# A change to a kernel

A Trainium2 kernel in raw Bass. Each change is traced through the code before it is run; then its result is given, and at the end why.

## The kernel

This version passes the check below. Parts that the changes do not touch are left out, as marked.

~~~python
import concourse.bass as bass
from concourse import mybir
from contextlib import ExitStack
def adaln_moe_two_layers(
    nc: bass.Bass,
    x: bass.AP,
    subj: bass.AP,
    lang: bass.AP,
    c0_w: bass.AP,
    c0_b: bass.AP,
    f0_router: bass.AP,
    f0_gate_up: bass.AP,
# ... lines 13 to 31 left out
    out: bass.AP,
):
# ... lines 34 to 39 stand in the diff
    ds = bass.ds
    P = 128
    T, H = x.shape
    B = subj.shape[1]
    S = T // B
    NSUB = c0_w.shape[0]
    E0, _, F0x2 = f0_gate_up.shape
    F0 = F0x2 // 2
    C0 = F0 // P
    NLANG = c1_b2.shape[0]
    A = c1_w1.shape[1] // NLANG
    E1, _, F1 = f1_w1.shape
    C1 = F1 // P
    TOP_K = 2
    CAP = min(max(4, -(-TOP_K * 5 * T // (4 * E1))), T)
# ... lines 55 to 58 left out
    NT = T // P
    G = 4
    NG = NT // G
    GB = G * P // S
    GP = G * P
    QB = P // S
    NBLK = NT + E0 - 1
    NBLKP = -(-NBLK // 4) * 4
    U = 2
    UP = U * P
    GPE = CAP // UP
    NQ = E1 * GPE
# ... lines 71 to 73 left out
    HID = NLANG * A
    NCH = -(-HID // P)
    TAIL = HID - (NCH - 1) * P
    LASTK = TAIL + NLANG
    KROWS = [P] * (NCH - 1) + [LASTK]
    assert CAP % UP == 0 and TAIL % 32 == 0 and NG % 2 == 0 and E1 % 2 == 0 and GPE % 2 == 1
    rows0 = nc.dram_tensor("rows0", (NBLKP * P, ROW), fp32).ap()
    back0 = nc.dram_tensor("back0", (T, H), fp32).ap()
    rows1 = nc.dram_tensor("rows1", (E1 * CAP, ROW), fp32).ap()
    back1 = nc.dram_tensor("back1", (TOP_K * T, H), fp32).ap()
    x_g = x.rearrange("(g i p) h -> g p i h", p=P, i=G)
    out_g = out.rearrange("(g i p) h -> g p i h", p=P, i=G)
    back0_g = back0.rearrange("(g i p) h -> g p i h", p=P, i=G)
# ... lines 87 to 90 left out
    with ctx:
        def sb(name, shape, dt=fp32):
            return ctx.enter_context(nc.sbuf_tensor(name, shape, dt))
        def sem(name):
            return ctx.enter_context(nc.semaphore(name))
        acc = sb("acc", [P, NT, H])
        featT = sb("featT", [P, T])
        disp = sb("disp", [P, NT, ROW])
        c0w = sb("c0w", [P, NSUB * H])
        w_gu = sb("w_gu", [P, E0 * F0x2])
        w_dn = sb("w_dn", [P, E0 * C0 * H])
        shg = sb("shg", [P, F0])
        shu = sb("shu", [P, F0])
        shd = sb("shd", [P, C0, H])
        rt0 = sb("rt0", [P, E0])
        rt1 = sb("rt1", [P, E1])
# ... lines 107 to 113 stand in the diff
        sw2 = sb("sw2", [P, C1, H])
# ... lines 115 to 125 stand in the diff
        GX = 4 * F1
        grp_x = [w_gu[:, GX + k * U * ROW:GX + (k + 1) * U * ROW].rearrange("p (u r) -> p u r", r=ROW)
                 for k in range(NX)]
# ... lines 129 to 134 stand in the diff
        blk_y = [sb(f"blk_y{s}", [P, H]) for s in range(4)]
        blk_i = [sb(f"blk_i{s}", [P, 1], i32) for s in range(4)]
# ... lines 137 to 143 left out
        ident = sb("ident", [P, P])
# ... lines 145 to 147 left out
        subjI = sb("subjI", [NSUB, B], i32)
        langI = sb("langI", [NLANG, B], i32)
# ... lines 150 to 157 stand in the diff
        c0bT = sb("c0bT", [P, B])
        gamT = sb("gamT", [P, B])
        betT = sb("betT", [P, B])
        RT = NT // 4
# ... lines 162 to 170 left out
        before = sb("before", [P, E1], bf16)
# ... lines 172 to 184 left out
        padF = sb("padF", [P, E0])
        endE = sb("endE", [P, E0])
        ones_f = sb("ones_f", [P, E0])
# ... lines 188 to 195 stand in the diff
        rstd = [sb(f"rstd{k}", [P, G]) for k in range(2)]
        nmr = [sb(f"nmr{k}", [P, G]) for k in range(2)]
        epsc = sb("epsc", [P, 1])
        PS = [ctx.enter_context(nc.psum_tensor(f"PS{i}", [P, 512], fp32)) for i in range(8)]
        x_ld = [sem(f"x_ld{g}") for g in range(NG)]
        ld_small = sem("ld_small")
        ld_c0w = sem("ld_c0w")
        ld_tab = sem("ld_tab")
# ... lines 204 to 206 left out
        ld_l1 = sem("ld_l1")
        zero0 = sem("zero0")
        zero1 = sem("zero1")
        poolk = sem("poolk")
        dch = sem("dch")
        dve_ready = sem("dve_ready")
        pe_tab = sem("pe_tab")
# ... lines 214 to 230 left out
        blocks0 = sem("blocks0")
# ... lines 232 to 249 left out
        e_ix = sem("e_ix")
        y0_ld = [sem(f"y0_ld{k}") for k in range(4)]
# ... lines 252 to 257 stand in the diff
        b_var = sem("b_var")
        b_std = sem("b_std")
# ... lines 260 to 278 left out
        s_dn = sem("s_dn")
        s_ac = sem("s_ac")
# ... lines 281 to 288 stand in the diff
        q_oc = sem("q_oc")
        q_ix = sem("q_ix")
# ... lines 291 to 296 left out
        mm = nc.tensor.matmul
        def at(ap, i):
            return ap[i] if isinstance(i, int) else ap[ds(i, 1)].squeeze(0)
        def tile(buf, i):
# ... lines 301 to 310 stand in the diff
            for g in range(1, NG):
                sp.dma_start(acc[:, g * G:(g + 1) * G, :], x_g[g]).then_inc(x_ld[g], 16)
# ... lines 313 to 319 stand in the diff
                             zrow[:, 0:zw]).then_inc(zero0, 16)
            sp.dma_start(w_gu[:, :].rearrange("p (e f) -> p e f", e=E0),
# ... lines 322 to 330 left out
            sp.wait_ge(dve_ready, 1)
            sp.dma_start(a_w1[:, 0:HID], c1_w1).then_inc(ld_l1, 16)
            for c in range(NCH - 1):
                sp.dma_start(a_w2[:, c, :], c1_w2[c * P:(c + 1) * P, :]).then_inc(ld_l1, 16)
                sp.dma_start(a_b1[:, c:c + 1], c1_b1[c * P:(c + 1) * P, :]).then_inc(ld_l1, 16)
            c = NCH - 1
            sp.dma_start(a_w2[0:TAIL, c, :], c1_w2[c * P:HID, :]).then_inc(ld_l1, 16)
            sp.dma_start(a_w2[TAIL:LASTK, c, :], c1_b2).then_inc(ld_l1, 16)
            sp.dma_start(a_b1[0:TAIL, c:c + 1], c1_b1[c * P:HID, :]).then_inc(ld_l1, 16)
            sp.dma_start(sw1[:, :], f1_sh_w1).then_inc(ld_l1, 16)
            sp.dma_start(sw2[:, :, :], f1_sh_w2.rearrange("(c p) h -> p c h", p=P)).then_inc(ld_l1, 16)
            sp.dma_start(sb1[:, :], f1_sh_b1).then_inc(ld_l1, 16)
            sp.dma_start(sb2[:, :], f1_sh_b2.partition_broadcast(P)).then_inc(ld_l1, 16)
            def load_block(j, s, first=False):
# ... lines 345 to 347 left out
                sp.dma_start(blk_x[s][:, :], at(rows0_b, j)).then_inc(bx_ld[s], 16)
# ... lines 349 to 351 left out
            with sp.Fori(0, NBLKP // 4 - 1) as it:
                for s in range(4):
                    load_block(it * 4 + (4 + s), s)
            for s in range(4):
                sp.wait_ge(by_st[s], 16 * (NBLKP // 4))
# ... lines 357 to 377 stand in the diff
            for m in range(NX):
                load_group(m, m, first=True)
# ... lines 380 to 389 stand in the diff
                sp.wait_ge(gy_st[k], 16 * U * (NQ // 2))
            for g in range(NG):
                for k in range(TOP_K):
                    sp.dma_start(back[k][g], back1_g[k, g]).then_inc(fy_ld[g], 16)
            for g in range(NG):
                sp.wait_ge(f_ac, g + 1)
                sp.dma_start(out_g[g], acc[:, g * G:(g + 1) * G, :]).then_inc(o_st, 16)
            sp.wait_ge(o_st, 16 * NG)
# ... lines 398 to 412 stand in the diff
            gp.memset(rst1[:, :].rearrange("p (e i) -> p e i", i=RT)[:, :, 0:1], 0.0).then_inc(poolk, 1)
            gp.iota(rowI[:, :], pattern=[[1, 1]], base=0, channel_multiplier=1).then_inc(poolk, 1)
            gp.iota(codes[:, :], pattern=[[-P, NT]], base=FAR, channel_multiplier=-1,
                    allow_small_or_imprecise_dtypes=True).then_inc(poolk, 1)
            gp.iota(revE[:, :], pattern=[[-1, E0]], base=E0, channel_multiplier=0,
                    allow_small_or_imprecise_dtypes=True).then_inc(poolk, 1)
            gp.iota(baseE[:, :], pattern=[[CAP, E1]], base=-DROP, channel_multiplier=0,
                    allow_small_or_imprecise_dtypes=True).then_inc(poolk, 1)
            gp.iota(jrow[:, :], pattern=[[P, NBLKP]], base=0, channel_multiplier=0,
# ... lines 422 to 428 stand in the diff
            pool.wait_ge(poolk, 19)
            gp.tensor_copy(disp[:, :, H:ROW], codes[:, :].unsqueeze(2)).then_inc(codes0, 1)
            pool.wait_ge(zero0, 16 * (NBLKP // 4))
# ... lines 432 to 440 left out
            with pool.Fori(0, NBLKP // 4) as it:
                for s in range(4):
                    pool.wait_ge(e_oc, it * 4 + (s + 1))
# ... lines 444 to 477 left out
        def _(eng):
            sc = nc.scalar
            def cp(dst, src):
                return sc.activation(dst, src, ACT.Copy)
# ... lines 482 to 505 left out
            for n in range(NG):
                for c in range(C0):
                    eng.wait_ge(pe_gu, 2 * C0 * n + 2 * c + 1)
                    if n >= 1:
                        eng.wait_ge(act_done, C0 * (n - 1) + c + 1)
# ... lines 511 to 515 left out
            def copy_xT(j, k):
                eng.wait_ge(e_xt, j + 1)
                cp(blk_xT[k][:, :], PS[5 + k][:, 0:P]).then_inc(e_xc, 1)
            def silu(j, k):
                eng.wait_ge(e_gu, j + 1)
                sc.activation(blk_s[k][:, :], PS[k][:, 0:F0], ACT.Silu).then_inc(e_sl, 1)
            def copy_aT(j, k):
                eng.wait_ge(e_ta, j + 1)
                cp(blk_aT[k][:, :], PS[2 + k][:, 0:F0]).then_inc(e_at, 1)
# ... lines 525 to 536 left out
            for j in range(NBLKP - 4, NBLKP):
                act_stage(j, j % 2, last=j == NBLKP - 1)
            copy_aT(NBLKP - 1, (NBLKP - 1) % 2)
# ... lines 540 to 546 stand in the diff
                   PS[6][:, :].rearrange("p (i h) -> p i h", h=H)).then_inc(b_tk, 1)
            def shared1_silu(n):
                for c in range(C1):
                    eng.wait_ge(s_gu, C1 * n + c + 1)
                    eng.wait_ge(b_w2, NG)
                    if n >= 2:
                        eng.wait_ge(s_dn, n - 1)
# ... lines 554 to 556 left out
            for n in range(NG + 2):
                if n + 1 < NG:
                    copy_x1(n + 1)
                if n < NG:
                    for c in range(NCH):
                        eng.wait_ge(b_w1, NCH * n + c + 1)
                        if n >= 2:
                            eng.wait_ge(b_w2, n - 1)
                        sc.activation(act[n % 2][0:KROWS[c], c, :], PS[1 + c][0:KROWS[c], :], ACT.Relu,
                                      bias=a_b1[0:KROWS[c], c:c + 1]).then_inc(b_rl, 1)
                if 1 <= n < NG + 1:
                    k = (n - 1) % 2
                    eng.wait_ge(b_var, n)
# ... lines 570 to 572 left out
                if 1 <= n < NG + 1:
                    eng.wait_ge(b_nb, n)
# ... lines 575 to 580 left out
            eng.wait_ge(ex_in, 1)
            sc.activation(t1[:, 0:NT * E1], t1[:, 0:NT * E1], ACT.Exp).then_inc(ex_out, 1)
            eng.preload_act_table(ACT.Silu)
            for n in range(1, NG):
# ... lines 585 to 608 stand in the diff
                    ins = sc.activation(back[1][g][:, i, :], back[1][g][:, i, :], ACT.Copy,
                                        scale=wk[:, 1, g * G + i:g * G + i + 1])
                ins.then_inc(f_sc, 1)
        @block.vector
        def _(dve):
            v = nc.vector
            chain = [0]
            def link(ins):
                chain[0] += 1
                ins.then_inc(dch, 1)
# ... lines 619 to 625 stand in the diff
            dve.wait_ge(poolk, 19)
            link(v.tensor_copy(rowF[:, :], rowI[:, :]))
            link(v.tensor_scalar(other[:, :], colL[:, :], rowF[0:NLANG, :], -BIG, ALU.not_equal, ALU.mult))
            dve.wait_ge(ld_tab, 16 * 7)
# ... lines 630 to 632 left out
            v.engine_nop().then_inc(dve_ready, 1)
            dve.wait_ge(pe_tab, 1)
# ... lines 635 to 650 left out
            for n in range(NG + 1):
                if n >= 1:
                    m = n - 1
                    dve.wait_ge(pe_ht, n)
                    v.tensor_tensor(featT[:, m * GP:n * GP].rearrange("p (b s) -> p b s", s=S),
                                    PS[5][:, :].rearrange("p (b s) -> p b s", s=S),
                                    bc(c0bT[:, m * GB:n * GB].unsqueeze(2), [P, GB, S]),
                                    ALU.add).then_inc(hT_done, 1)
# ... lines 659 to 663 left out
                if n >= 1:
                    dve.wait_ge(pe_l, n)
                    v.tensor_copy(lg[:, m * G * E0:n * G * E0], PS[6][:, 0:G * E0]).then_inc(lg_done, 1)
# ... lines 667 to 669 left out
            def glu0(n):
                for c in range(C0):
                    dve.wait_ge(sil_done, C0 * n + c + 1)
                    dve.wait_ge(pe_gu, 2 * C0 * n + 2 * c + 2)
                    if n >= 2:
                        dve.wait_ge(pe_dn, n - 1)
                    v.tensor_tensor(act[n % 2][:, c, :], PS[2 * c + 1][:, :], sil[:, c, :],
                                    ALU.mult).then_inc(act_done, 1)
            def add0(n):
                dve.wait_ge(pe_dn, n + 1)
                a = acc[:, n * G:(n + 1) * G, :]
                v.tensor_tensor(a, a, PS[4][:, :].rearrange("p (i h) -> p i h", h=H), ALU.add).then_inc(acc0, 1)
# ... lines 682 to 694 left out
            link(v.tensor_tensor(t3[:, :], t3[:, :], mask[:, :], ALU.mult))
            link(v.tensor_reduce(slotF[:, 0, :], by_t(t3[:, :], NT), AX.X, ALU.add))
            v.tensor_copy(slot[:, 0, :], slotF[:, 0, :]).then_inc(slots0, 1)
# ... lines 698 to 705 stand in the diff
                add0(n - 1)
            def index(j, s, turn, first=False):
                dve.wait_ge(bx_ld[s], turn * 16 + 16)
                if not first:
                    dve.wait_ge(by_st[s], turn * 16)
                v.tensor_scalar(blk_i[s][:, :], blk_x[s][:, H:ROW], -1.0, float(FAR), ALU.mult,
                                ALU.add).then_inc(e_ix, 1)
            def glu(j, k):
                dve.wait_ge(e_sl, j + 1)
                v.tensor_tensor(blk_a[k][:, :], PS[k][:, F0:F0x2], blk_s[k][:, :], ALU.mult).then_inc(e_ac, 1)
# ... lines 716 to 728 left out
            for j in range(NBLKP - 2, NBLKP):
                result(j, j % 4)
            dve.wait_ge(acc0, NG)
# ... lines 732 to 738 stand in the diff
                cols = slice(k * WE + i0 * E1, k * WE + (i0 + n) * E1)
                link(v.scalar_tensor_tensor(out=keep[:, cols], in0=pos, scalar=float(CAP), in1=mask[:, cols],
                                            op0=ALU.is_lt, op1=ALU.mult))
# ... lines 742 to 747 left out
                v.tensor_scalar(slot[:, k, i0:i0 + n], slotF[:, k, i0:i0 + n], float(DROP), None,
                                ALU.add).then_inc(slots1, 1)
            def first_choices(r):
                cols = slice(r * RT * E1, (r + 1) * RT * E1)
# ... lines 752 to 754 left out
            def first_slots(r):
# ... lines 756 to 758 left out
                    link(v.tensor_copy(before[:, :], last))
# ... lines 760 to 768 stand in the diff
                    first_slots((n - 3) * G // RT - 1)
                if 1 <= n < NG + 1:
# ... lines 771 to 773 left out
                    dve.wait_ge(x1_done, n)
# ... lines 775 to 784 left out
                if 2 <= n < NG + 2:
# ... lines 786 to 790 left out
                    v.tensor_tensor(f3, f3, bc(betT[:, g * GB:(g + 1) * GB].unsqueeze(2), [P, GB, S]),
                                    ALU.add).then_inc(b_xn, 1)
                if 1 <= n < NG + 1:
                    dve.wait_ge(b_std, n)
                    link(v.reciprocal(rstd[k][:, :], rstd[k][:, :]))
                    v.scalar_tensor_tensor(out=nmr[k][:, :], in0=mv[:, :, 0], scalar=-1.0, in1=rstd[k][:, :],
                                           op0=ALU.mult, op1=ALU.mult).then_inc(b_nb, 1)
# ... lines 798 to 811 left out
            v.tensor_tensor(te(t1[:, 0:WE], E1), te(lg[:, 0:WE], E1), bc(m1[:, :].unsqueeze(2), L3),
                            ALU.subtract).then_inc(ex_in, 1)
# ... lines 814 to 843 left out
            def q_index(k, turn):
# ... lines 845 to 870 stand in the diff
                    t = g * G + i
                    ins = v.scalar_tensor_tensor(out=acc[:, t, :], in0=back[0][g][:, i, :], scalar=wk[:, 0, t:t + 1],
                                                 in1=acc[:, t, :], op0=ALU.mult, op1=ALU.add)
                link(ins)
                dve.wait_ge(f_sc, g + 1)
                a = acc[:, g * G:(g + 1) * G, :]
                v.tensor_tensor(a, a, back[1][g], ALU.add).then_inc(f_ac, 1)
        @block.tensor
# ... lines 879 to 890 stand in the diff
                    pe.wait_ge(xT_done, n)
# ... lines 892 to 898 stand in the diff
                if n >= 1:
# ... lines 900 to 908 left out
                if n < NG:
# ... lines 910 to 912 left out
                    _, offs = nc.values_load_multi_w_load_instructions(
                        w0off[0:1, n * GB:(n + 1) * GB], engines=(mybir.EngineType.PE,), min_val=0,
                        max_val=(NSUB - 1) * H, skip_runtime_bounds_check_because="subjects are under NSUB")
# ... lines 916 to 957 left out
            mm(PS[5][:, :], ones_b[:, :], seen[:, :], start=False, stop=True).then_inc(pe_rank0, 1)
# ... lines 959 to 962 left out
            def x_tr(j, s, turn, k):
                pe.wait_ge(bx_ld[s], turn * 16 + 16)
                tr(PS[5 + k][:, 0:P], blk_x[s][:, 0:H]).then_inc(e_xt, 1)
            def gate_up(j, k, off):
                pe.wait_ge(e_xc, j + 1)
                mm(PS[k][:, :], blk_xT[k][:, :], w_gu[:, ds(off, F0x2)], start=True, stop=True).then_inc(e_gu, 1)
            def a_tr(j, k):
                pe.wait_ge(e_ac, j + 1)
                for c in range(C0):
                    last = tr(tile(PS[2 + k], c), tile(blk_a[k], c))
                last.then_inc(e_ta, 1)
            def down(j, k, off, first=False):
                pe.wait_ge(e_at, j + 1)
                if not first:
                    pe.wait_ge(e_oc, j - 1)
                for c in range(C0):
# ... lines 979 to 1029 stand in the diff
            WE = NT * E1
            def rank1(r):
                cols = slice(r * RT * E1, (r + 1) * RT * E1)
# ... lines 1033 to 1041 left out
            def shared1_up(n):
                for c in range(C1):
                    if n >= 1:
# ... lines 1045 to 1067 stand in the diff
                    rank1((n - 3) * G // RT - 1)
                if 1 <= n < NG + 1:
                    m = n - 1
                    pe.wait_ge(b_rl, NCH * n)
# ... lines 1072 to 1101 left out
            def shared1_down(n):
                pe.wait_ge(s_sl, C1 * (n + 1))
                if n >= 1:
                    pe.wait_ge(s_ac, n)
                for i in range(G):
                    for c in range(C1):
                        last = mm(tile(PS[4], i), tile(act[n % 2][:, c, :], i), sw2[:, c, :],
                                  start=c == 0, stop=c == C1 - 1)
                last.then_inc(s_dn, 1)
            shared1_down(0)
# ... lines 1112 to 1123 stand in the diff
            shared1_down(NG - 1)
            def q_tr(k, turn):
                pe.wait_ge(gx_ld[k], turn * 16 + 16)
                for u in range(U):
                    last = tr(tile(PS[0], u), grp_x[k][:, u, 0:H])
# ... lines 1129 to 1136 stand in the diff
                pe.wait_ge(q_sl, q * C1 + C1)
                if not first:
                    pe.wait_ge(q_oc, q - 1)
                for u in range(U):
                    for c in range(C1):
                        last = mm(PS[5 + k][:, u * P:(u + 1) * P], act[k][:, c, u * P:(u + 1) * P],
# ... lines 1143 to 1166 stand in the diff
def kernel(**inputs):
    import numpy as np
# ... lines 1169 to 1175 left out
    nl, _, na = lw1.shape
# ... lines 1177 to 1213 left out
~~~

## The check

Each version is built for the chip and then run in the instruction-level simulator with its race detector on. The run must end, and the outputs must be finite and agree with the reference within bounds. A version can fail by a data race, a semaphore race, a deadlock, NaN or inf, wrong values, a read of memory that it has not written, or a refusal by the build. The simulator fills memory that was never written with NaN and refuses most reads of bytes that still belong to an earlier tile. The race detector takes semaphore waits and drains, with what follows from them, as order. Queue order serves between TensorE's matmuls and transposes, except in the row-tile case below; on another engine it does not order a compute instruction's write after an earlier compute instruction's read, whatever the distance. It also counts as data races, when nothing orders them, two engines on one PSUM bank and 32-partition quadrant, reads included; two matmuls from different row tiles of one tiling mode into one bank and quadrant; and two Pool instructions in which different Q7 cores both read or both write the same 16 partitions, the cores being counted from each operand's start partition. A wait on an engine's compute instruction covers its earlier compute instructions. Most reads of SBUF or PSUM bytes last written under another tensor's name are refused, padding included.

## Change 1, to the kernel above

~~~diff
--- before.py
+++ after.py
@@ -34,6 +34,7 @@
     fp32 = mybir.dt.float32
     bf16 = mybir.dt.bfloat16
     i32 = mybir.dt.int32
+    fp32r = mybir.dt.float32r
     ALU = mybir.AluOpType
     ACT = mybir.ActivationFunctionType
     AX = mybir.AxisListType
@@ -107,7 +108,9 @@
         c0bs = sb("c0bs", [NSUB, H])
         gam = sb("gam", [NLANG, H])
         bet = sb("bet", [NLANG, H])
-        a_w1 = sb("a_w1", [P, (NCH - 1) * P + LASTK])
+        a_w1 = sb("a_w1", [P, NCH * P])
+        a_w1h = sb("a_w1h", [P, NCH * P], fp32r)
+        a_w1l = sb("a_w1l", [P, NCH * P], fp32r)
         a_w2 = sb("a_w2", [P, NCH, H])
         a_b1 = sb("a_b1", [P, NCH])
         sw1 = sb("sw1", [P, F1])
@@ -115,11 +118,13 @@
         sb1 = sb("sb1", [P, C1])
         sb2 = sb("sb2", [P, H])
         xT = [sb(f"xT{k}", [P, GP]) for k in range(2)]
+        xh = [sb(f"xh{k}", [P, GP], fp32r) for k in range(2)]
+        xl = [sb(f"xl{k}", [P, GP], fp32r) for k in range(2)]
         condS = sb("condS", [P, G, H])
         act = [sb(f"act{k}", [P, C1, GP]) for k in range(2)]
         sil = sb("sil", [P, C0, GP])
-        y0g = [sb(f"y0g{k}", [P, G, H]) for k in range(4)]
-        nrm = [sb(f"nrm{k}", [P, G, H]) for k in range(2)]
+        y0g = [w_dn[:, k * GP:(k + 1) * GP].rearrange("p (i h) -> p i h", h=H) for k in range(4)]
+        nrm = [c0w[:, k * GP:(k + 1) * GP].rearrange("p (i h) -> p i h", h=H) for k in range(2)]
         w1r = [w_gu[:, k * F1:(k + 1) * F1] for k in range(2)]
         w2r = [w_gu[:, (2 + k) * F1:(3 + k) * F1].rearrange("p (c h) -> p c h", c=C1) for k in range(2)]
         NX = GPE
@@ -129,6 +134,8 @@
         FX = GX + NX * U * ROW
         back = [[a[:, o + g * GP:o + (g + 1) * GP].rearrange("p (i h) -> p i h", h=H) for g in range(NG)]
                 for a, o in ((w_dn, 0), (w_gu, FX))]
+        w1h = [sb(f"w1h{k}", [P, F1], fp32r) for k in range(2)]
+        w1l = [sb(f"w1l{k}", [P, F1], fp32r) for k in range(2)]
         b1r = [sb(f"b1r{k}", [P, C1]) for k in range(2)]
         b2r = [sb(f"b2r{k}", [P, H]) for k in range(2)]
         blk_x = [sb(f"blk_x{s}", [P, ROW]) for s in range(4)]
@@ -150,8 +157,8 @@
         w0off = sb("w0off", [1, B], i32)
         rowI = sb("rowI", [P, 1], i32)
         rowF = sb("rowF", [P, 1])
-        colL = sb("colL", [NLANG, HID + NLANG])
-        other = sb("other", [NLANG, HID + NLANG], bf16)
+        colL = sb("colL", [NLANG, NCH * P])
+        other = sb("other", [NLANG, NCH * P], bf16)
         hot0 = sb("hot0", [NSUB, B])
         hot1 = sb("hot1", [NLANG, B])
         hot1b = sb("hot1b", [NLANG, B], bf16)
@@ -188,8 +195,7 @@
         jrow = sb("jrow", [1, NBLKP])
         cmpj = sb("cmpj", [1, NBLKP, E0 - 1])
         bexp = sb("bexp", [1, NBLKP])
-        guo = sb("guo", [1, NBLKP], i32)
-        dno = sb("dno", [1, NBLKP], i32)
+        w_at = sb("w_at", [1, NBLKP + 2, 2], i32)
         cnt1 = sb("cnt1", [P, E1])
         bn6 = sb("bn6", [P, G, 6])
         mv = sb("mv", [P, G, 2])
@@ -252,6 +258,8 @@
         x1_done = sem("x1_done")
         b_xt = sem("b_xt")
         b_xc = sem("b_xc")
+        b_xl = sem("b_xl")
+        b_ws = sem("b_ws")
         b_w1 = sem("b_w1")
         b_rl = sem("b_rl")
         b_w2 = sem("b_w2")
@@ -281,8 +289,11 @@
         gx_ld = [sem(f"gx_ld{k}") for k in range(NX)]
         gy_st = [sem(f"gy_st{k}") for k in range(2)]
         w_ld = [sem(f"w_ld{k}") for k in range(2)]
+        wb_ld = [sem(f"wb_ld{k}") for k in range(2)]
         q_xt = sem("q_xt")
         q_xc = sem("q_xc")
+        q_xl = sem("q_xl")
+        w_sp = sem("w_sp")
         q_gu = sem("q_gu")
         q_sl = sem("q_sl")
         q_dn = sem("q_dn")
@@ -301,10 +312,10 @@
             return buf[:, i * P:(i + 1) * P]
         @block.sync
         def _(sp):
+            sp.dma_start(acc[:, 0:G, :], x_g[0]).then_inc(x_ld[0], 16)
             sp.dma_start(w0off[:, :], subj).then_inc(ld_small, 16)
             sp.dma_start(subjI[:, :], subj.partition_broadcast(NSUB)).then_inc(ld_tab, 16)
             sp.dma_start(langI[:, :], lang.partition_broadcast(NLANG)).then_inc(ld_tab, 16)
-            sp.dma_start(acc[:, 0:G, :], x_g[0]).then_inc(x_ld[0], 16)
             for dst, src in ((c0bs[:, :], c0_b), (gam[:, :], c1_gamma), (bet[:, :], c1_beta),
                              (rt0[:, :], f0_router), (rt1[:, :], f1_router)):
                 sp.dma_start(dst, src).then_inc(ld_tab, 16)
@@ -313,7 +324,7 @@
             sp.dma_start(shg[:, :], f0_sh_gate).then_inc(ld_sh0, 16)
             sp.dma_start(shu[:, :], f0_sh_up).then_inc(ld_sh0, 16)
             sp.dma_start(shd[:, :, :], f0_sh_down.rearrange("(c p) h -> p c h", p=P)).then_inc(ld_sh0, 16)
-            sp.wait_ge(poolk, 1)
+            sp.wait_ge(poolk, 3)
             zw = ROW * 4
             for r in range(0, NBLKP * P, P * 4):
                 sp.dma_start(rows0[r:r + P * 4, :].rearrange("(p a) r -> p (a r)", p=P),
@@ -357,21 +368,25 @@
             for g in range(NG):
                 if g >= 4:
                     sp.wait_ge(x1_done, g - 3)
-                sp.dma_start(y0g[g % 4][:, :, :], back0_g[g]).then_inc(y0_ld[g % 4], 16)
-            def load_weights(e, k, free_at=None):
+                sp.dma_start(y0g[g % 4], back0_g[g]).then_inc(y0_ld[g % 4], 16)
+            def load_weights(e, k, split=None):
+                if split is not None:
+                    sp.wait_ge(w_sp, split)
+                sp.dma_start(w1r[k], at(f1_w1, e)).then_inc(w_ld[k], 16)
+            def load_rest(e, k, free_at=None):
                 if free_at is not None:
                     sp.wait_ge(q_oc, free_at)
-                sp.dma_start(w1r[k], at(f1_w1, e)).then_inc(w_ld[k], 16)
-                sp.dma_start(w2r[k], at(f1_w2, e).rearrange("(c p) h -> p c h", p=P)).then_inc(w_ld[k], 16)
-                sp.dma_start(b1r[k][:, :], at(f1_b1, e)).then_inc(w_ld[k], 16)
-                sp.dma_start(b2r[k][:, :], f1_b2[ds(e, 1), :].partition_broadcast(P)).then_inc(w_ld[k], 16)
+                sp.dma_start(w2r[k], at(f1_w2, e).rearrange("(c p) h -> p c h", p=P)).then_inc(wb_ld[k], 16)
+                sp.dma_start(b1r[k][:, :], at(f1_b1, e)).then_inc(wb_ld[k], 16)
+                sp.dma_start(b2r[k][:, :], f1_b2[ds(e, 1), :].partition_broadcast(P)).then_inc(wb_ld[k], 16)
             def load_group(m, k, first=False):
                 if not first:
                     sp.wait_ge(q_xt, m - (NX - 1))
                     sp.wait_ge(q_ix, m - (NX - 1))
                 sp.dma_start(grp_x[k], at(rows1_q, m)).then_inc(gx_ld[k], 16)
-            load_weights(0, 0)
-            load_weights(1, 1)
+            for e in range(2):
+                load_weights(e, e)
+                load_rest(e, e)
             for k in range(TOP_K):
                 for h in range(2):
                     sp.wait_ge(sc1[k][h], 16 * (NT // 2))
@@ -380,10 +395,13 @@
             with sp.Fori(0, E1 // 2 - 1) as it:
                 for u in range(2 * GPE):
                     load_group(it * (2 * GPE) + (NX + u), u % NX)
+                    if u == 0:
+                        load_weights(it * 2 + 2, 0, it * 2 + 1)
                     if u == GPE:
-                        load_weights(it * 2 + 2, 0, it * (2 * GPE) + GPE)
+                        load_rest(it * 2 + 2, 0, it * (2 * GPE) + GPE)
+                        load_weights(it * 2 + 3, 1, it * 2 + 2)
                     if u == 2 * GPE - 1:
-                        load_weights(it * 2 + 3, 1, it * (2 * GPE) + 2 * GPE)
+                        load_rest(it * 2 + 3, 1, it * (2 * GPE) + 2 * GPE)
             for m in range(NX + (E1 // 2 - 1) * 2 * GPE, NQ):
                 load_group(m, m % NX)
             for k in range(2):
@@ -398,15 +416,16 @@
         @block.gpsimd
         def _(pool):
             gp = nc.gpsimd
+            gp.memset(ident[:, :], 0.0).then_inc(poolk, 1)
+            pool.wait_ge(poolk, 1)
+            gp.affine_select(out=ident[:, :], in_=ident[:, :], compare_op=ALU.not_equal, fill=1.0,
+                             base=0, pattern=[[-1, P]], channel_multiplier=1).then_inc(poolk, 1)
             gp.memset(zrow[:, :], 0.0).then_inc(poolk, 1)
-            gp.memset(ident[:, :], 0.0).then_inc(poolk, 1)
             gp.memset(tri[:, :], -1.0).then_inc(poolk, 1)
             gp.memset(ones_b[:, :], 1.0).then_inc(poolk, 1)
             gp.memset(rst[:, :], 1.0).then_inc(poolk, 1)
             gp.memset(rst1[:, :], 1.0).then_inc(poolk, 1)
-            pool.wait_ge(poolk, 6)
-            gp.affine_select(out=ident[:, :], in_=ident[:, :], compare_op=ALU.not_equal, fill=1.0,
-                             base=0, pattern=[[-1, P]], channel_multiplier=1).then_inc(poolk, 1)
+            pool.wait_ge(poolk, 7)
             gp.affine_select(out=tri[:, :], in_=tri[:, :], compare_op=ALU.is_ge, fill=0.0,
                              base=0, pattern=[[-1, P]], channel_multiplier=1).then_inc(poolk, 1)
             gp.memset(rst[:, :].rearrange("p (e i) -> p e i", i=NT)[:, :, 0:1], 0.0).then_inc(poolk, 1)
@@ -422,7 +441,7 @@
                     allow_small_or_imprecise_dtypes=True).then_inc(poolk, 1)
             gp.iota(colL[:, 0:HID], pattern=[[1, NLANG], [0, A]], base=0, channel_multiplier=0,
                     allow_small_or_imprecise_dtypes=True).then_inc(poolk, 1)
-            gp.iota(colL[:, HID:HID + NLANG], pattern=[[1, NLANG]], base=0, channel_multiplier=0,
+            gp.iota(colL[:, HID:NCH * P], pattern=[[1, NCH * P - HID]], base=0, channel_multiplier=0,
                     allow_small_or_imprecise_dtypes=True).then_inc(poolk, 1)
             gp.memset(ones_f[:, :], 1.0).then_inc(poolk, 1)
             gp.memset(epsc[:, :], LN_EPS).then_inc(poolk, 1)
@@ -540,7 +559,7 @@
             eng.wait_ge(ld_l1, 16 * (2 * (NCH - 1) + 8))
             def copy_x1(n):
                 eng.wait_ge(b_xt, n + 1)
-                cp(xT[n % 2][:, :], PS[0][:, :]).then_inc(b_xc, 1)
+                cp(xh[n % 2][:, :], PS[0][:, :]).then_inc(b_xc, 1)
             def copy_rows(m):
                 eng.wait_ge(b_bt, m + 1)
                 cp(disp[:, m * G:(m + 1) * G, 0:H],
@@ -585,24 +604,27 @@
                 shared1_silu(n)
             def q_copy(q, q_slot):
                 eng.wait_ge(q_xt, q + 1)
-                cp(xT[q_slot][:, 0:UP], PS[0][:, 0:UP]).then_inc(q_xc, 1)
-            def q_silu(q, k, e):
+                cp(xh[q_slot][:, 0:UP], PS[0][:, 0:UP]).then_inc(q_xc, 1)
+            def q_silu(q, k, e, biases=None):
+                if biases is not None:
+                    eng.wait_ge(wb_ld[e], biases)
                 for c in range(C1):
                     if c % 2 == 0:
                         eng.wait_ge(q_gu, q * (C1 // 2) + (c // 2 + 1))
                     sc.activation(act[k][:, c, 0:UP], PS[1 + k * (C1 // 2) + c // 2][:, (c % 2) * UP:(c % 2 + 1) * UP],
                                   ACT.Silu, bias=b1r[e][:, c:c + 1]).then_inc(q_sl, 1)
-            def q_stage(q, k, e, last=False):
+            def q_stage(q, b, it48=0, last=False):
                 if not last:
-                    q_copy(q + 1, 1 - k)
-                q_silu(q, k, e)
+                    q_copy(q + 1, (b + 1) % 2)
+                q_silu(q, b % 2, b // GPE % 2,
+                       it48 + (b // (2 * GPE) + 1) * 48 if b % GPE == 0 else None)
             q_copy(0, 0)
-            q_stage(0, 0, 0)
+            q_stage(0, 0)
             with eng.Fori(0, E1 // 2 - 1) as it:
                 for u in range(2 * GPE):
-                    q_stage(it * (2 * GPE) + (1 + u), (1 + u) % 2, (1 + u) // GPE % 2)
+                    q_stage(it * (2 * GPE) + (1 + u), 1 + u, it * 48)
             for q in range(1 + (E1 // 2 - 1) * 2 * GPE, NQ):
-                q_stage(q, q % 2, q // GPE % 2, last=q == NQ - 1)
+                q_stage(q, q, last=q == NQ - 1)
             for g in range(NG):
                 eng.wait_ge(fy_ld[g], 16 * TOP_K)
                 for i in range(G):
@@ -619,7 +641,8 @@
                 dve.wait_ge(dch, chain[0])
             def bc(ap, shape):
                 return ap.to_broadcast(shape)
-            v.memset(a_w1[:, HID:(NCH - 1) * P + LASTK], 0.0)
+            v.memset(a_w1[:, HID:NCH * P], 0.0)
+            link(v.memset(w_at[:, :, :], 0))
             v.memset(a_b1[TAIL:LASTK, NCH - 1:NCH], 1.0).then_inc(dve_ready, 1)
             dve.wait_ge(ld_small, 16)
             link(v.tensor_scalar(w0off[:, :], w0off[:, :], float(H), None, ALU.mult))
@@ -698,8 +721,8 @@
             link(v.tensor_tensor(cmpj[:, :, :], bc(jrow[:, :].unsqueeze(2), [1, NBLKP, E0 - 1]),
                                  bc(endE[0:1, 0:E0 - 1].unsqueeze(1), [1, NBLKP, E0 - 1]), ALU.is_ge))
             link(v.tensor_reduce(bexp[:, :], cmpj[:, :, :], AX.X, ALU.add))
-            v.tensor_scalar(guo[:, :], bexp[:, :], float(F0x2), None, ALU.mult)
-            v.tensor_scalar(dno[:, :], bexp[:, :], float(C0 * H), None, ALU.mult).then_inc(blocks0, 1)
+            v.tensor_scalar(w_at[:, 0:NBLKP, 0], bexp[:, :], float(F0x2), None, ALU.mult)
+            v.tensor_scalar(w_at[:, 2:NBLKP + 2, 1], bexp[:, :], float(C0 * H), None, ALU.mult).then_inc(blocks0, 1)
             for n in range(1, NG + 1):
                 if n < NG:
                     glu0(n)
@@ -732,7 +755,7 @@
             def residual(n):
                 dve.wait_ge(y0_ld[n % 4], 16 * (n // 4 + 1))
                 a = acc[:, n * G:(n + 1) * G, :]
-                v.tensor_tensor(a, a, y0g[n % 4][:, :, :], ALU.add).then_inc(x1_done, 1)
+                v.tensor_tensor(a, a, y0g[n % 4], ALU.add).then_inc(x1_done, 1)
             WE = NT * E1
             L3 = [P, NT, E1]
             def choice_slots(k, i0, n, pos):
@@ -760,9 +783,21 @@
                 else:
                     link(v.tensor_tensor(before[:, :], before[:, :], last, ALU.add))
                 choice_slots(0, r * RT, RT, PS[7][:, WE:WE + RT * E1])
+            def x1_low(n):
+                dve.wait_ge(b_xc, n + 1)
+                if n >= 2:
+                    dve.wait_ge(b_w1, NCH * (n - 1))
+                v.tensor_tensor(xl[n % 2][:, :], PS[0][:, :], xh[n % 2][:, :].bitcast(fp32),
+                                ALU.subtract).then_inc(b_xl, 1)
+            dve.wait_ge(ld_l1, 16 * (2 * (NCH - 1) + 8))
+            link(v.tensor_copy(a_w1h[:, :], a_w1[:, :]))
+            v.tensor_tensor(a_w1l[:, :], a_w1[:, :], a_w1h[:, :].bitcast(fp32), ALU.subtract).then_inc(b_ws, 1)
             residual(0)
+            x1_low(0)
             residual(1)
             for n in range(NG + 3):
+                if n + 1 < NG:
+                    x1_low(n + 1)
                 if n + 2 < NG:
                     residual(n + 2)
                 if (n - 3) * G % RT == 0 and n > 3:
@@ -845,26 +880,41 @@
                 dve.wait_ge(gx_ld[k], turn * 16 + 16)
                 v.tensor_scalar(grp_i[k][:, :], grp_x[k][:, :, H], -1.0, float(FAR), ALU.mult,
                                 ALU.add).then_inc(q_ix, 1)
+            def q_low(q, k):
+                dve.wait_ge(q_xc, q + 1)
+                v.tensor_tensor(xl[k][:, 0:UP], PS[0][:, 0:UP], xh[k][:, 0:UP].bitcast(fp32),
+                                ALU.subtract).then_inc(q_xl, 1)
+            def split_weights(k, loaded):
+                dve.wait_ge(w_ld[k], loaded)
+                link(v.tensor_copy(w1h[k][:, :], w1r[k]))
+                v.tensor_tensor(w1l[k][:, :], w1r[k], w1h[k][:, :].bitcast(fp32), ALU.subtract).then_inc(w_sp, 1)
             def q_result(q, k, e, turn=None):
                 dve.wait_ge(q_dn, q + 1)
                 if turn is not None:
                     dve.wait_ge(gy_st[k], turn * (16 * U))
                 v.tensor_tensor(grp_y[k][:, :, :], PS[5 + k][:, 0:UP].rearrange("p (u h) -> p u h", h=H),
                                 bc(b2r[e][:, :].unsqueeze(1), [P, U, H]), ALU.add).then_inc(q_oc, 1)
+            def q_stage(q, b, it1=0, it2=0, itg=0):
+                if not (isinstance(q, int) and q + 2 >= NQ):
+                    q_index((b + 2) % NX, it2 + (b + 2) // NX)
+                    q_low(q + 2, b % 2)
+                q_result(q, b % 2, b // GPE % 2, itg + b // 2 if b >= 2 else None)
+                if b % (2 * GPE) == 1:
+                    split_weights(1, 16 * (it1 + b // (2 * GPE) + 1))
+                if b % (2 * GPE) == GPE + 1 and not (isinstance(q, int) and q + GPE >= NQ):
+                    split_weights(0, 16 * (it1 + b // (2 * GPE) + 2))
+            split_weights(0, 16)
             q_index(0, 0)
             q_index(1, 0)
+            q_low(0, 0)
+            q_low(1, 1)
             for q in range(2):
-                q_index(q + 2, 0)
-                q_result(q, q, 0)
+                q_stage(q, q)
             with dve.Fori(0, E1 // 2 - 1) as it:
                 for u in range(2 * GPE):
-                    b = 2 + u
-                    q_index((b + 2) % NX, it * 2 + (b + 2) // NX)
-                    q_result(it * (2 * GPE) + b, b % 2, b // GPE % 2, it * GPE + b // 2)
+                    q_stage(it * (2 * GPE) + (2 + u), 2 + u, it, it * 2, it * GPE)
             for q in range(2 + (E1 // 2 - 1) * 2 * GPE, NQ):
-                if q + 2 < NQ:
-                    q_index((q + 2) % NX, (q + 2) // NX)
-                q_result(q, q % 2, q // GPE % 2, q // 2)
+                q_stage(q, q)
             for g in range(NG):
                 dve.wait_ge(fy_ld[g], 16 * TOP_K)
                 for i in range(G):
@@ -879,12 +929,6 @@
         def _(pe):
             def tr(dst, src, k=P):
                 return nc.tensor.transpose(dst, src, ident[0:k, 0:k])
-            pe.wait_ge(dve_ready, 2)
-            pe.wait_ge(ld_tab, 16 * 7)
-            pe.wait_ge(poolk, 19)
-            mm(PS[6][:, 0:B], c0bs[:, :], hot0[:, :], start=True, stop=True)
-            mm(PS[6][:, B:2 * B], gam[:, :], hot1[:, :], start=True, stop=True)
-            mm(PS[6][:, 2 * B:3 * B], bet[:, :], hot1[:, :], start=True, stop=True).then_inc(pe_tab, 1)
             def x_in(n):
                 pe.wait_ge(x_ld[n], 16)
                 if n >= 1:
@@ -892,7 +936,14 @@
                 for i in range(G):
                     last = tr(tile(PS[0], i), acc[:, n * G + i, :])
                 last.then_inc(pe_xt, 1)
+            pe.wait_ge(poolk, 2)
             x_in(0)
+            pe.wait_ge(dve_ready, 2)
+            pe.wait_ge(ld_tab, 16 * 7)
+            pe.wait_ge(poolk, 19)
+            mm(PS[6][:, 0:B], c0bs[:, :], hot0[:, :], start=True, stop=True)
+            mm(PS[6][:, B:2 * B], gam[:, :], hot1[:, :], start=True, stop=True)
+            mm(PS[6][:, 2 * B:3 * B], bet[:, :], hot1[:, :], start=True, stop=True).then_inc(pe_tab, 1)
             for n in range(NG + 1):
                 if n + 1 < NG:
                     x_in(n + 1)
@@ -979,51 +1030,46 @@
                     last = mm(PS[4 if k == 0 else 7][:, 0:H], blk_aT[k][:, c * P:(c + 1) * P],
                               w_dn[:, ds(off + c * H, H)], start=c == 0, stop=c == C0 - 1)
                 last.then_inc(e_dn, 1)
-            def offsets(tab, at, n, most):
+            def offsets(j, n):
                 _, vals = nc.values_load_multi_w_load_instructions(
-                    tab[0:1, ds(at, n)], engines=(mybir.EngineType.PE,), min_val=0, max_val=most,
+                    w_at[0:1, ds(j, n), :].rearrange("o j k -> o (j k)"), engines=(mybir.EngineType.PE,), min_val=0,
+                    max_val=(E0 - 1) * max(F0x2, C0 * H),
                     skip_runtime_bounds_check_because="a count of at most E0 - 1, times the stride")
-                return vals
-            GU_MAX = (E0 - 1) * F0x2
-            DN_MAX = (E0 - 1) * C0 * H
+                return vals[0::2], [nc.s_assert_within(
+                    v, 0, (E0 - 1) * C0 * H, skip_runtime_bounds_check_because="the down weights' stride")
+                    for v in vals[1::2]]
             pe.wait_ge(acc0, NG)
             pe.wait_ge(blocks0, 1)
             pe.wait_ge(slots0, 1)
             pe.wait_ge(tok_done, NG)
             pe.wait_ge(ld_gu, 16)
             pe.wait_ge(ld_dn, 16)
-            def pe_stages(j0, turn, s_off, stages, offs_g, offs_d, lo=None):
-                for i in range(stages):
-                    s = i % 4
+            def pe_stages(j0, turn, offs_g, offs_d):
+                for i in range(len(offs_g)):
                     j = j0 + i
                     static = isinstance(j, int)
                     if not (static and j == NBLKP - 1):
-                        x_tr(j + 1, (s + 1) % 4, turn + (1 if s == 3 else 0), (s + 1) % 2)
-                    gate_up(j, s % 2, offs_g[i])
+                        x_tr(j + 1, (i + 1) % 4, turn + (i + 1) // 4, (i + 1) % 2)
+                    gate_up(j, i % 2, offs_g[i])
                     if not (static and j < 2):
-                        down(j - 2, s % 2, offs_d[i], first=static and j < 4)
+                        down(j - 2, i % 2, offs_d[i], first=static and j < 4)
                     if not (static and j < 1):
-                        a_tr(j - 1, (s + 1) % 2)
+                        a_tr(j - 1, (i + 1) % 2)
             x_tr(0, 0, 0, 0)
-            og = offsets(guo, 0, 4, GU_MAX)
-            od = offsets(dno, 0, 2, DN_MAX)
-            pe_stages(0, 0, 0, 4, og, [None, None] + list(od))
-            with pe.Fori(0, NBLKP // 4 - 2) as it:
-                og = offsets(guo, it * 4 + 4, 4, GU_MAX)
-                od = offsets(dno, it * 4 + 2, 4, DN_MAX)
-                pe_stages(it * 4 + 4, it + 1, 0, 4, og, od)
-            og = offsets(guo, NBLKP - 4, 4, GU_MAX)
-            od = offsets(dno, NBLKP - 6, 6, DN_MAX)
-            pe_stages(NBLKP - 4, NBLKP // 4 - 1, 0, 4, og, od)
-            down(NBLKP - 2, 0, od[4])
+            pe_stages(0, 0, *offsets(0, 4))
+            with pe.Fori(0, (NBLKP - 8) // 8) as it:
+                pe_stages(it * 8 + 4, it * 2 + 1, *offsets(it * 8 + 4, 8))
+            pe_stages(NBLKP - 4, NBLKP // 4 - 1, *offsets(NBLKP - 4, 4))
+            _, od = offsets(NBLKP, 2)
+            down(NBLKP - 2, 0, od[0])
             a_tr(NBLKP - 1, 1)
-            down(NBLKP - 1, 1, od[5])
+            down(NBLKP - 1, 1, od[1])
             pe.wait_ge(e_oc, NBLKP)
             pe.wait_ge(ld_l1, 16 * (2 * (NCH - 1) + 8))
             def x1_in(n):
                 pe.wait_ge(x1_done, n + 1)
                 if n >= 1:
-                    pe.wait_ge(b_xc, n)
+                    pe.wait_ge(b_xl, n)
                 for i in range(G):
                     last = tr(tile(PS[0], i), acc[:, n * G + i, :])
                 last.then_inc(b_xt, 1)
@@ -1045,23 +1091,26 @@
                         pe.wait_ge(s_sl, C1 * (n - 1) + c + 1)
                     mm(PS[c][:, :], sw1[:, c * P:(c + 1) * P], featT[:, n * GP:(n + 1) * GP],
                        start=True, stop=True).then_inc(s_gu, 1)
+            pe.wait_ge(b_ws, 1)
             x1_in(0)
             for n in range(NG + 3):
                 if n == NG + 1:
-                    pe.wait_ge(b_xc, NG)
+                    pe.wait_ge(b_xl, NG)
                     pe.wait_ge(b_rl, NCH * NG)
                     pe.wait_ge(b_var, NG)
                     shared1_up(0)
                 if n + 1 < NG:
                     x1_in(n + 1)
                 if n < NG:
-                    pe.wait_ge(b_xc, n + 1)
+                    pe.wait_ge(b_xl, n + 1)
                     if n >= 1:
                         pe.wait_ge(b_rl, NCH * n)
                     for c in range(NCH):
-                        cols = slice(c * P, c * P + KROWS[c])
-                        mm(PS[1 + c][0:KROWS[c], :], a_w1[:, cols], xT[n % 2][:, :], start=True, stop=False)
-                        mm(PS[1 + c][0:KROWS[c], :].rearrange("p (b s) -> p b s", s=S), other[:, cols],
+                        cols = slice(c * P, (c + 1) * P)
+                        mm(PS[1 + c][:, :], a_w1h[:, cols], xh[n % 2][:, :], start=True, stop=False)
+                        mm(PS[1 + c][:, :], a_w1h[:, cols], xl[n % 2][:, :], start=False, stop=False)
+                        mm(PS[1 + c][:, :], a_w1l[:, cols], xh[n % 2][:, :], start=False, stop=False)
+                        mm(PS[1 + c][:, :].rearrange("p (b s) -> p b s", s=S), other[:, cols],
                            hot1b[:, n * GB:(n + 1) * GB].unsqueeze(2).to_broadcast([NLANG, GB, S]),
                            start=False, stop=True).then_inc(b_w1, 1)
                 if (n - 3) * G % RT == 0 and n > 3:
@@ -1112,12 +1161,12 @@
             rank1(NT // RT - 1)
             shared1_up(1)
             shared1_up(2)
-            shared1_down(1)
             pe.wait_ge(b_tk, NG)
             pe.wait_ge(mk1, NT // RT + 1)
             mm(PS[6][:, 0:E1], ones_b[:, :], before[:, :], start=True, stop=True)
             mm(PS[5][:, 0:WE], tri[:, :], mask[:, WE:2 * WE], start=True, stop=False)
             mm(PS[5][:, 0:WE], ones_b[:, :], seen[:, WE:2 * WE], start=False, stop=True).then_inc(pe_rank1, 1)
+            shared1_down(1)
             for n in range(3, NG):
                 shared1_up(n)
                 shared1_down(n - 1)
@@ -1129,8 +1178,11 @@
                 last.then_inc(q_xt, 1)
             def q_up(q, k, e):
                 for c in range(C1):
-                    last = mm(PS[1 + k * (C1 // 2) + c // 2][:, (c % 2) * UP:(c % 2 + 1) * UP],
-                              w1r[e][:, c * P:(c + 1) * P], xT[k][:, 0:UP], start=True, stop=True)
+                    y = PS[1 + k * (C1 // 2) + c // 2][:, (c % 2) * UP:(c % 2 + 1) * UP]
+                    high, low = (w[e][:, c * P:(c + 1) * P] for w in (w1h, w1l))
+                    mm(y, high, xh[k][:, 0:UP], start=True, stop=False)
+                    mm(y, high, xl[k][:, 0:UP], start=False, stop=False)
+                    last = mm(y, low, xh[k][:, 0:UP], start=False, stop=True)
                     if c % 2 == 1:
                         last.then_inc(q_gu, 1)
             def q_down(q, k, e, first=False):
@@ -1143,24 +1195,24 @@
                                   w2r[e][:, c, :], start=c == 0, stop=c == C1 - 1)
                 last.then_inc(q_dn, 1)
             def q_stage(q, w, e, we, k, turn, weights=None, first=False, last=False):
-                pe.wait_ge(q_xc, q + 1)
+                pe.wait_ge(q_xl, q + 1)
                 if not last:
                     q_tr(k, turn)
                 if weights is not None:
-                    pe.wait_ge(w_ld[e], weights)
+                    pe.wait_ge(w_sp, weights)
                 q_up(q, w, e)
                 if not (isinstance(q, int) and q == 0):
                     q_down(q - 1, 1 - w, we, first=first)
-            def q_args(b, it2=0, it64=0):
+            def q_args(b, it2=0):
                 return (b % 2, b // GPE % 2, (b - 1) // GPE % 2, (b + 1) % NX, it2 + (b + 1) // NX,
-                        (it64 + (b // (2 * GPE) + 1) * 64) if b % GPE == 0 else None)
+                        it2 + (b // GPE + 1) if b % GPE == 0 else None)
             pe.wait_ge(s_ac, NG)
             q_tr(0, 0)
             for q in range(3):
                 q_stage(q, *q_args(q), first=True)
             with pe.Fori(0, E1 // 2 - 1) as it:
                 for u in range(2 * GPE):
-                    q_stage(it * (2 * GPE) + (3 + u), *q_args(3 + u, it * 2, it * 64))
+                    q_stage(it * (2 * GPE) + (3 + u), *q_args(3 + u, it * 2))
             for q in range(3 + (E1 // 2 - 1) * 2 * GPE, NQ):
                 q_stage(q, *q_args(q), last=q == NQ - 1)
             q_down(NQ - 1, (NQ - 1) % 2, (E1 - 1) % 2)
~~~

### Trace

1. The hunks in order.
   - `fp32r` is named.
   - `a_w1` is padded to `NCH * P`; `a_w1h`, `a_w1l`, `xh`, `xl`, `w1h`, `w1l` are added.
   - `y0g` becomes views of `w_dn`, and `nrm` views of `c0w`.
   - `colL` and `other` widen; `guo`/`dno` merge into `w_at`.
   - New semaphores: `b_xl`, `b_ws`, `wb_ld`, `q_xl`, `w_sp`.
   - SP: x group 0 loads first, the zero fill waits `poolk` 3, and weight loads split in two.
   - Pool: `ident` is built first, and the wait becomes 7.
   - ACT copies into `xh` and waits `wb_ld`.
   - DVE: memsets, `x1_low`, `q_low`, `split_weights`.
   - PE: early `x_in(0)`, eight-block trips, three-term matmuls, and `shared1_down(1)` moved behind the rank matmuls.

2. Sizes. `PS[k][:, F0:F0x2]` and banks 2c+1 below PS[4] suggest C0 = 2; `q_up` over banks 1 to 4 suggests C1 = 4. Taking T = 4096 and E1 = 8 gives CAP = 1280, GPE = 5, NX = 5, NQ = 40. `back` in `w_gu` then needs 2048 + 1290 + 4096 columns, so E0 = 16 fits. These are an inferred example; the input shapes are left out.

3. `y0g` over `w_dn`: can the load overwrite weights still read? SP first passes `sp.wait_ge(by_st[s], 16 * (NBLKP // 4))`. Those stores follow the block results, which follow `e_dn`, so the last `down` is complete. Four views take 2048 columns of 4096, under the same tensor name. `back[0]` later overwrites them after `gy_st`, long after the residual reads. `nrm` takes 1024 columns of `c0w`, which needs NSUB ≥ 8; NSUB is left out. The PE reads of `c0w` belong to layer 0's start and finish before layer 1.

4. Pool counts: `ident` 1, its select 2, `zrow` 3, `tri` 4, `ones_b` 5, `rst` 6, `rst1` 7, then the wait on 7. The total stays 19. SP's wait on 3 covers `zrow`, and PE's on 2 covers `ident`. `x_in(0)` still waits `x_ld[0]`.

5. Padding: `v.memset(a_w1[:, HID:NCH * P], 0.0)` fills every column the DMA omits. The second `colL` iota covers `NCH * P - HID` columns, so `other` has no unwritten part. Relu still reads only `KROWS[c]` rows, so the additional output rows are unused.

6. `w_at`: the memset is linked before the strided writes. Row j holds gate j and down j-2. With NBLKP = 48, trips cover 0..3, five times eight (4..43), then 44..47. At it = 0, i = 3 requests block 8 in slot 0, turn 1+1 = 2, correct. At i = 7 it requests block 12, slot 0, turn 3, correct. `offsets(48, 2)` reads down 46 and 47 and zero gates. A remainder of 4 would drop blocks; NT is a multiple of 8 through even NG, and E0 = 16 gives none. Sixteen values are live per trip against eight before; the Trainium skill does not give the register count, so a build risk remains.

7. Layer 1 low part. ACT copies PS[0] to `xh`, DVE waits `b_xc` n+1 and reads PS[0], and PE refills after `b_xl`. The engines never share bank 0. `xl[n % 2]` is rewritten after `b_w1 >= NCH * (n - 1)`, for n = 2 four increments if NCH = 4, which completes group 0. `xh` for n+2 is behind `x1_in(n+2)`, which waits `b_xl` n+2. Could `x1_low(n+1)` at the top of a DVE trip deadlock? It needs `x1_in(n+1)`, whose `residual(n+1)` ran a trip earlier, and ACT's previous trip, which needs `b_var` and `b_nb` from DVE's previous trip. It closes on the visible waits.

8. Operands: both sides of each new matmul are fp32r, written as fp32r by ACT or DVE. Subtractions have at most one PSUM input. The accumulation starts once, then adds. In `q_up` two halves share a bank, but the even group's three matmuls end before the odd group's `start=True`, which clears bits and no data, as the Trainium skill's PSUM page states.

9. Layer 1 experts: `w_sp` counts. `split_weights(0, 16)` gives 1, after q = 1 gives 2, q = 6 gives 3, q = 11 gives 4. PE wants 1 at q = 0, 2 at 5, 3 at 10, 4 at 15. At q = 35 it wants 8; DVE's eighth split is at q = 31, waiting `16 * (2 + 1 + 1)` = 64, the fourth load of slot 1. At q = 36 the guard `q + GPE >= NQ` skips. Good.

10. Are `w1h[0]` bytes still read when q = 6 splits? `q_result(6)` waited `q_dn` 7, so `q_up(0..4)` is complete. For `w1h[1]` at q = 11 the same wait covers 5..9. SP reloads `w1r[0]` with expert 2 after `w_sp >= 1`, and expert 3 after 2: both sources already split.

11. `wb_ld`: ACT waits 48 at q = 0 and 5, 96 at 10 and 15, 192 at 30 and 35. Three DMAs per load match. Reloads wait `q_oc` 5 and 10, so `w2r`, `b1r`, `b2r` are free. PE and DVE inherit the wait through `q_sl` and `q_dn`.

12. `q_low(q+2)` overwrites `xl[q % 2]` after `q_xc` q+3. That copy needs `q_tr(q+2)`, which PE issues after `q_up(q)`. For liveness: `q_low(2)` needs ACT's silu(0), which needs `q_up(0)` with `w_sp` 1 and `q_xl` 1, both produced earlier. No cycle. SP at it = 1, u = 0 needs `w_sp` 3, from q = 6, while group 15 needs `q_xt` 11 and `q_ix` 11.

13. Moved `shared1_down(1)`: the rank matmuls now wait `b_tk` and `mk1` before it. Could DVE wait `s_dn` 2 before giving `mk1`? Those DVE lines are left out. ACT's `silu(2)` waits only `s_dn` 1, so the visible part has no cycle.

14. Space: in the example about 20 KiB is added and 12 KiB freed; the total cannot be formed.

15. Forecast: no fault follows from the printed lines. The riskiest new access is the rewrite of `w1h[k]` under PE, closed by `dve.wait_ge(q_dn, q + 1)` before `split_weights`. Residual doubt lies in registers, space and the moved rank wait.

Verdict before the run: it passes the check (chance of passing: 77 in 100).

### Result

The version failed with a data race.

~~~text
RaceCondition: Single-core race (core 0)
READ(w1h0) without proper synchronization with prior op WRITE(w1h0) which is DVE instruction #545, but this READ is only synchronized with DVE instructions through #540.
Prior Instruction I-2552 : DVE TensorCopy wait:S[w_ld0]>=R[DVE_tmp_2549] out=[dt.float32r@w1h0_set:[[512, 128], [1, 512]]] in=[dt.float32@w_gu_set:[[8192, 128], [1, 512]]]  update:S[dch]++1
Current Instruction I-2554 : DVE TensorTensor wait:S[dch]>=155 out=[dt.float32r@w1l0_set:[[512, 128], [1, 512]]] in=[dt.float32@w_gu_set:[[8192, 128], [1, 512]], dt.float32@w1h0_set:[[512, 128], [1, 512]]] op=AluOpType.subtract  update:S[w_sp]++1
~~~

## Trying a fix

The subtract I-2554 reads `w1h0` while the copy I-2552, DVE #545, is ordered only through #540; its wait is `dch` >= 155. The copy waits on `w_ld0` against a register, so this split stands inside `dve.Fori`. `link` takes its threshold from the Python counter `chain[0]`, fixed when the body is built. A trip executes two linked copies, at b = 6 and b = 11. After the first trip `dch` already stands above 155, so the second trip's copy to `w1h[0]` need not be done. `link(v.tensor_copy(w1h[k][:, :], w1r[k]))` set this off. The copy to `w1h[1]` has the same fault, and `link(ins)` after the loop waits too low. A repair must supply a threshold that grows with the trip. Semaphores per slot, counted by loads, do so and keep `link` out of the loop, which mends all three places.

~~~diff
--- before.py
+++ after.py
@@ -295,4 +295,5 @@
         q_xl = sem("q_xl")
         w_sp = sem("w_sp")
+        w_hi = [sem(f"w_hi{k}") for k in range(2)]
         q_gu = sem("q_gu")
         q_sl = sem("q_sl")
@@ -885,7 +886,8 @@
                 v.tensor_tensor(xl[k][:, 0:UP], PS[0][:, 0:UP], xh[k][:, 0:UP].bitcast(fp32),
                                 ALU.subtract).then_inc(q_xl, 1)
-            def split_weights(k, loaded):
-                dve.wait_ge(w_ld[k], loaded)
-                link(v.tensor_copy(w1h[k][:, :], w1r[k]))
+            def split_weights(k, loads):
+                dve.wait_ge(w_ld[k], loads * 16)
+                v.tensor_copy(w1h[k][:, :], w1r[k]).then_inc(w_hi[k], 1)
+                dve.wait_ge(w_hi[k], loads)
                 v.tensor_tensor(w1l[k][:, :], w1r[k], w1h[k][:, :].bitcast(fp32), ALU.subtract).then_inc(w_sp, 1)
             def q_result(q, k, e, turn=None):
@@ -901,8 +903,8 @@
                 q_result(q, b % 2, b // GPE % 2, itg + b // 2 if b >= 2 else None)
                 if b % (2 * GPE) == 1:
-                    split_weights(1, 16 * (it1 + b // (2 * GPE) + 1))
+                    split_weights(1, it1 + (b // (2 * GPE) + 1))
                 if b % (2 * GPE) == GPE + 1 and not (isinstance(q, int) and q + GPE >= NQ):
-                    split_weights(0, 16 * (it1 + b // (2 * GPE) + 2))
-            split_weights(0, 16)
+                    split_weights(0, it1 + (b // (2 * GPE) + 2))
+            split_weights(0, 1)
             q_index(0, 0)
             q_index(1, 0)
~~~

Each slot is split once per load, so its nth copy raises `w_hi[k]` to n and the subtract waits for exactly n, in every trip. With no `link` left in the loop, `dch` and `chain[0]` agree again for the last additions. The patch costs two semaphores; the total in use is not printed in full. The larger risk is a second fault in code that the run had not reached, such as the last trips or the tail. Chance of passing: 88 in 100.

The patched version passed the check.

The pass confirms that a copy-to-subtract wait which grows with the trip removes the race, and that the build accepts two more semaphores; the patched version was not run on a chip. The patch cures the fault. It gives up no overlap and no part of the change. In the message it is the read by I-2554, not the copy #545, that is synchronized only through #540. A threshold that grows is also not the only repair: an unlinked copy with a drain between it and the subtract would be ordered too. The corrected count at the final `link(ins)` was not tested alone.

## Why change 1 failed

On a semaphore that every trip raises and nothing lowers, a threshold fixed while the kernel is built orders only the first run of a repeated wait; `chain[0] += 1` in `link` makes such a number. Before the change no printed line called `link` inside this loop, so the two counts agreed. The Trainium skill's VectorE page says the DRAIN does not make a same-engine read after write safe, so the missing order is a real chip hazard.

The trace in hindsight. Step 9 ran `w_sp` through the loop but never ran `dch`, the wait inside the same `split_weights`. Step 10 checked only PE's use of `w1h`, and step 15 named `dve.wait_ge(q_dn, q + 1)` as the closing line, leaving the copy-to-subtract dependency on DVE untested. The forecast in step 15 that no fault follows from the printed lines was false. It was taken that `link` orders its successor anywhere; `chain = [0]` and `with dve.Fori(0, E1 // 2 - 1) as it:`, read together, would have shown otherwise.

The trace also missed the effect after the loop: the final `link(ins)` stands before `v.tensor_tensor(a, a, back[1][g], ALU.add)` and depends on the same count.

The `w_sp` numbers of step 9 recount correctly, and the patched version leaves them as they are. The message's widths 512 and 8192 fit the sizes of step 2.

To carry over. When a helper that waits on a Python-side counter is called inside a hardware loop, compute its threshold and the semaphore's value on the second trip and after the loop. Where each trip raises the semaphore and nothing lowers it, the threshold has to grow with the trip, or a drain has to give the order.
